# A change to a kernel

A Trainium2 kernel in raw Bass. Each change is traced through the code before it is run; then its result is given, and at the end why.

## The inputs

From the reference program:

~~~python
kernel_name = 'mk_lm_tower_d1_tok_ids768_r4_43e9fb'
~~~

The reference program's inputs, by name, type and shape:

~~~text
x: int32 [64, 128]
L0_tok_weight: float32 [50257, 192]
L0_attn_gate1: float32 []
L0_attn_in_proj_w: float32 [1030, 192]
L0_attn_conv_w: float32 [640, 4]
L0_attn_conv_b: float32 [640]
L0_attn_dt_bias: float32 [6]
L0_attn_A_log: float32 [6]
L0_attn_D: float32 [6]
L0_attn_norm_w: float32 [384]
L0_attn_out_proj_w: float32 [192, 384]
L0_ffn_Wsc: float32 [192, 4]
L0_ffn_bsc: float32 [4]
L0_ffn_W1c: float32 [4, 192, 768]
L0_ffn_b1c: float32 [4, 768]
L0_ffn_W2c: float32 [4, 768, 192]
L0_ffn_b2c: float32 [4, 192]
L0_ffn_Wsu: float32 [192, 4]
L0_ffn_bsu: float32 [4]
L0_ffn_W1u: float32 [4, 192, 768]
L0_ffn_b1u: float32 [4, 768]
L0_ffn_W2u: float32 [4, 768, 192]
L0_ffn_b2u: float32 [4, 192]
~~~

## The kernel

This version passes the check below. Parts that the changes do not touch are left out, as marked.

~~~python
from contextlib import ExitStack
import concourse.bass as bass
from concourse import mybir
F32 = mybir.dt.float32
I32 = mybir.dt.int32
BF16 = mybir.dt.bfloat16
ALU = mybir.AluOpType
ACT = mybir.ActivationFunctionType
AX = mybir.AxisListType
ds = bass.ds
P = 128
SEQS, L = 64, 128
NT = SEQS * L
# ... lines 14 to 27 left out
CAP = NT // NE
# ... lines 29 to 33 left out
TL = UT * P
TT = tuple((n // TL + NE + 1) // 2 for n in (NT, NT - CAP))
LEAST = (NT // (2 * TL), 1)
# ... lines 37 to 42 left out
PER = 4
EARLY = 8
FIRST = 2
# ... lines 46 to 63 left out
def wait(eng, sem, value):
    if not (isinstance(value, int) and value <= 0):
        eng.wait_ge(sem, value)
def wait_apart(eng, sem, value, marks):
    if not (isinstance(value, int) and value <= 0):
        eng.wait_ge(sem, value)
        if not isinstance(value, int):
            eng.sem_inc(marks, 1)
class Chain:
    def __init__(self, eng, sem, turn, steps):
        self.eng, self.sem, self.base, self.steps, self.n = eng, sem, turn * steps, steps, 0
    def __call__(self, ins, marks=None):
        self.n += 1
        ins.then_inc(self.sem, 1)
        if marks is None:
            self.eng.wait_ge(self.sem, self.base + self.n)
        else:
            wait_apart(self.eng, self.sem, self.base + self.n, marks)
# ... lines 82 to 84 left out
    def join(self, to=None):
        self.eng.wait_ge(self.sem, self.base + (self.n if to is None else to))
# ... lines 87 to 104 left out
def pipeline(body, turns=LAST_SSD + 1):
    for t in range(turns):
        body(t, *groups(t))
def build(nc, A, out):
    with ExitStack() as ctx:
# ... lines 110 to 138 left out
        turn_of = [sb(f"turn_of{m}", [1, 2, 2 * TT[m] + 2], I32) for m in range(2)]
# ... lines 140 to 142 left out
        trow = sb("trow", [1, 4, 2 * TT[0] + 2])
        slot_u = sb("slot_u", [P, SEQS], I32)
        iota = sb("iota", [1, 2 * TT[0] + 2])
# ... lines 146 to 185 left out
        st2, mv2 = sb("st2", [P, GS, 6], c=a), sb("mv2", [P, GS, 2], c=a)
        rstd2, shift2, minus2, var2 = (sb(n, [P, GS], c=a) for n in ("rstd2", "shift2", "minus2", "var2"))
        dl, el, pk = (sb(n, [P, 2 * GS, 2, NE], c=a) for n in ("dl", "el", "pk"))
        oh = sb("oh", [P, 2 * GS, 2, NE], c=a)
        m8, e8, s8 = (sb(n, [P, 2 * GS, 2], c=a) for n in ("m8", "e8", "s8"))
        dst = sb("dst", [P, 2 * GS, NE], c=a)
        dest = sb("dest", [P, 2 * GS], c=a)
        desti = sb("desti", [P, 2, 2 * GS], I32, c=a)
        a.close()
        ids, ids_s = sb("ids", [P, 2, UT, LINE], I32), sb("ids_s", [P, 2, UT, LINE], I32)
        xg = sb("xg", [P, 2, UT, 2 * D])
        w1a_t, w1b_t = sb("w1a_t", [P, 2, F]), sb("w1b_t", [P, 2, FH])
        fx_a, fx_b = sb("fx_a", [P, TL]), sb("fx_b", [P, TL])
        ht = sb("ht", [P, 2, FC, TL])
        osb, res = sb("osb", [P, 2, UT, D]), sb("res", [P, 2, UT, D])
        og = sb("og", [P, 2, UT, D])
        key, cmp_, eqk = sb("key", [P, NE, SEQS]), sb("cmp_", [P, NE, SEQS]), sb("eqk", [P, NE, SEQS])
        scn, tmp = sb("scn", [P, NE, SEQS]), sb("tmp", [P, NE, SEQS])
        thr, cand, tot, step, need = (sb(n, [P, NE]) for n in ("thr", "cand", "tot", "step", "need"))
        base, won, got, lost, above_n = (sb(n, [P, NE]) for n in ("base", "won", "got", "lost", "above_n"))
        cnt_s = sb("cnt_s", [P, NE], BF16)
        zero = sb("zero", [P, SEQS])
        drop = sb("drop", [P, SEQS])
        slotf = sb("slotf", [P, SEQS])
        NC = NE * SEQS + NE
        cnt_a, cnt_b, ones_b, lt_b = (sb(n, [P, w], BF16) for n, w in (("cnt_a", NC), ("cnt_b", NC), ("ones_b", P), ("lt_b", P)))
        w1a_u = sb("w1a_u", [P, NE * F])
        w1b_u = sb("w1b_u", [P, NE * FH])
        w2s_u = sb("w2s_u", [P, NE * FC * D])
        b1s_u, b2s_u = sb("b1s_u", [P, NE * FC]), sb("b2s_u", [P, NE * D])
        tp, mm0, mm1, sg0, sg1, cx, yb, misc = (bank(n) for n in ("tp", "mm0", "mm1", "sg0", "sg1", "cx", "yb", "misc"))
        mm = [mm0, mm1]
        def tile_bank(g, m):
            return (mm0, mm1, sg0, sg1, cx, yb, mm0, mm1)[m] if g == 0 else mm[m % 2]
        hid, outp = ((mm0, mm1), (sg0, sg1)), (cx, yb)
        PFC, OUTC = 0, 128
        s_ids, s_wa, s_wc, s_wu, s_fill = sem("token_ids"), sem("weights_a"), sem("weights_c"), sem("weights_u"), sem("lists_filled")
        s_clear = sem("fill_values")
        s_const, s_prep, s_pe_, s_sig = sem("constants"), sem("prepared"), sem("exp_a_log"), sem("exp_gate")
        s_idx, s_q, s_rd = sem("gather_index"), sem("quant_scale"), sem("rounded")
        s_gath = [sem(f"gathered{p}") for p in range(2)]
        s_vr = sem("var1_s")
        s_ve, s_rstd, s_rs1, s_xn, s_hx = sem("stats1"), sem("rstd1_s"), sem("norm1_s"), sem("xn_s"), sem("hx_s")
        s_tr1, s_xt = sem("transposed1"), sem("xt_s")
        s_mm, s_ci, s_cv, s_xbc, s_z = sem("projected"), sem("conv_started"), sem("conv_done"), sem("xbc_s"), sem("z_s")
        s_zc = sem("z_copied")
        s_nr2 = sem("norm2_s")
        s_dab, s_u, s_dt = sem("dt_abs"), sem("dt_exp"), sem("dt_s")
        s_side, s_sdc, s_sdt = sem("side_products"), sem("side_copied"), sem("side_transposed")
        s_ct, s_rows, s_sg, s_e, s_cx, s_xd, s_m, s_yp, s_yd, s_y2 = (sem(n) for n in (
            "step_sums", "step_sum_rows", "seg_sums", "decays", "cb_and_x", "xd_s", "mixed", "y_product", "y_read", "y_gated"))
        s_sq, s_sd, s_rs, s_o, s_h1, s_ve2, s_rstd2, s_xn2 = (sem(n) for n in (
            "y_squared", "side_values", "rms", "out_product", "h1_s", "stats2", "rstd2_s", "xn2_s"))
        s_d, s_el, s_oh, s_pf, s_dest = (sem(n) for n in (
            "logits", "router_exp", "one_hot", "prefixes", "dest_s"))
        s_st = [sem(f"stored{p}") for p in range(2)]
        s_sc = [sem(f"listed{p}") for p in range(2)]
        c_pool = sem("pool_chain")
        ch = {n: sem(f"chain_{n}") for n in STEPS}
        s_cmp, s_cnt, s_tab, s_slot = sem("compared"), sem("counted"), sem("tiles_listed"), sem("slots_found")
        s_su = [sem(f"listed_u{p}") for p in range(2)]
        s_dts, s_free = sem("dt_values"), sem("stage_a_done")
        s_early = sem("early_units_listed")
        marks_dve, marks_pe, marks_pool, marks_act, marks_sp = (
            sem(f"marks_{n}") for n in ("dve", "pe", "pool", "act", "sp"))
        c_setup, c_find = sem("chain_setup"), sem("chain_lists")
        block = ctx.enter_context(nc.Block())
        hr_by_seq = hr_dram[0:NT, :].rearrange("(b l) c -> l b c", l=L)
        s_mean, s_wot, s_wots, s_fused, s_wy = (sem(n) for n in (
            "route_means", "w_out_transposed", "w_out_turned", "route_fused", "route_weights"))
        s_xw, s_lg = sem("route_from_x"), sem("route_values")
        n_wa = 16 * 21
        n_w = 16 * (2 + 4 * NE)
        f_w, f_t, f_x, f_m1, f_ge, f_m2, f_r, f_o = (sem(n) for n in (
            "unit_weights", "unit_transposed", "unit_x", "unit_hidden_product", "unit_gelu", "tile_out_product",
            "unit_rest", "tile_out"))
        f_id, f_is, f_g, f_og, f_s = ([sem(f"{n}{v}") for v in range(2)] for n in (
            "unit_ids", "unit_ids_kept", "unit_gathered", "unit_out_gathered", "unit_scattered"))
        def turn_count(eng, m):
            return LEAST[m] + eng.value_load(turns_n[m][0:1, 0:1], min_val=0, max_val=TT[m] - LEAST[m])
# ... lines 266 to 276 stand in the diff
                return m, i, 0
            if m == 1 and isinstance(i, int) and i == 0:
                m, i = 0, before
            return m, i - 1, (v - lag) % 2
        def load_biases(eng, to, names, done):
            for dst_, name in zip(to, names):
                eng.dma_start(dst_[:, :], A[name]).then_inc(done, 16)
        def load_expert(eng, e, to, names, done):
            w1a_, w1b_, w2_ = to
            w1, w2 = (A[n] for n in names)
            eng.dma_start(w1a_[:, ds(e * F, F)], w1[ds(e, 1), 0:P, :].rearrange("e p f -> p (e f)")).then_inc(done, 16)
            for n in range(2):
                eng.dma_start(w1b_[n * DB:(n + 1) * DB, ds(e * FH, FH)],
                              w1[ds(e, 1), P:D, n * FH:(n + 1) * FH].rearrange("e p f -> p (e f)")).then_inc(done, 16)
            eng.dma_start(w2_[:, ds(e * FC * D, FC * D)].rearrange("p (c n) -> p c n", c=FC),
                          w2[ds(e, 1), :, :].rearrange("e (c p) n -> p (e c) n", p=P)).then_inc(done, 16)
        def experts_sp(sp, store):
            def lists_ready(m):
                sp.wait_ge(s_tab, m + 1)
                if m == 0:
                    sp.wait_ge(s_fill, 80)
                    for p in range(2):
                        sp.wait_ge(s_sc[p], listed(p, BATCHES))
                else:
                    for p in range(2):
                        sp.wait_ge(s_su[p], 16 * (LIST_V[p] * LIST_T + (1 - p) * (SEQS - sum(LIST_V) * LIST_T)))
            def load_ids(to, m, i, v, done):
                row = sp.value_load(turn_of[m][0:1, 0, ds(2 * i + v, 1)], min_val=0, max_val=NLIST - TL)
                rows = (list_c, list_u)[m][ds(row, TL), :].rearrange("(p t) o -> p t o", t=UT)
                sp.dma_start(to[:, v, :, :], rows).then_inc(done, 16)
            before = [0]
            def body(m, i, v, turn_):
                wait_apart(sp, f_g[v], 16 * UT * turn_, marks_sp)
                load_ids(ids, m, i, v, f_id[v])
                if not (isinstance(turn_, int) and turn_ < 1):
                    wait_apart(sp, f_s[v], 16 * UT * (turn_ - 1), marks_sp)
                    bm, bi, bv = unit_back(m, i, v, before[0], 2)
                    load_ids(ids_s, bm, bi, bv, f_is[v])
            sp.wait_ge(s_early, 1)
            sp.wait_ge(s_fill, 80)
            for p in range(2):
                sp.wait_ge(s_sc[p], listed(p, KNOWN))
            sp.wait_ge(s_mm, (XT + ZT) * NG)
            turn(0, 0, 0, body)
            store(LAST_SSD, *groups(LAST_SSD))
            store(NG + 2, *groups(NG + 2))
            turn(0, 1, 1, body)
            store(NG + 3, *groups(NG + 3))
            for i in range(FIRST, EARLY // 2):
                turn(0, i, i, body)
            lists_ready(0)
            before[0] = turns(sp, 0, EARLY // 2, 0, body)
            lists_ready(1)
            turn(1, 0, before[0], body)
            n = turns(sp, 1, 1, before[0], body)
            for v in range(2):
                wait_apart(sp, f_s[v], 16 * UT * (before[0] + n - 1), marks_sp)
                load_ids(ids_s, 1, n - 1, v, f_is[v])
        @block.sync
        def _(sp):
            sp.dma_start(xids[:, :], A["x_t"]).then_inc(s_ids, 16)
            for dst_, src in (
                (win_a[:, :], A["w_in"][0:P, :]), (win_b[0:DB, :], A["w_in"][P:D, :]), (win_b[DB:P, :], A["w_in"][P:D, :]),
                (cw[:, :, :], A["conv_w"].rearrange("(m p) k -> p m k", p=P)),
                (cb[:, :], A["conv_b"]),
                (nega[:, :], A["a_log"]), (dskip[:, :], A["d_skip"]),
                (nw[:, :], A["norm_w"]), (gate[:, :], A["gate"]),
                (wo[:, :, :], A["w_out"].rearrange("(m p) n -> p m n", p=P)),
                (wr_a[:, :], A["w_route"][0:P, :]), (wr_b[:, :], A["w_route"][P:D, :]),
                (wd_a[:, :], A["w_dt"][0:P, :]), (wd_b[:, :], A["w_dt"][P:D, :]),
                (wq[:, :], A["w_sq"]), (side_c[:, :], A["side_c"]), (b_route[:, :], A["b_route"]),
                (seg_c[:, :, :], A["seg_c"].rearrange("p (k n) -> p k n", k=2)),
                (w4[:, :], A["w4"]), (iota[:, :], A["iota"]), (base_e[:, :], A["base_e"]),
            ):
                sp.dma_start(dst_, src).then_inc(s_wa, 16)
            sp.wait_ge(s_clear, 1)
            sp.dma_start(hr_dram[NT:NT + P, :], zrow[:, :]).then_inc(s_fill, 16)
            sp.wait_ge(s_xn, 1)
            load_biases(sp, (b1s, b2s), ("b1c", "b2c"), s_wc)
            for e in range(NE):
# ... lines 357 to 365 left out
            def body(t, g1, g2, g3, g4, g5):
                if g5 is not None:
                    sp.wait_ge(s_xn2, g5 + 1)
                    if g2 is not None:
                        sp.wait_ge(s_ci, XT * g2 + 5)
                    sp.dma_start(hr_by_seq[:, GS * g5:GS * (g5 + 1), :], hr[:, g5 % 2, :, :]).then_inc(s_st[g5 % 2], 16)
            pipeline(body, LAST_SSD)
            experts_sp(sp, body)
        @block.gpsimd
        def _(pool):
# ... lines 376 to 421 left out
            def body(t, g1, g2, g3, g4, g5):
# ... lines 423 to 445 left out
                    nc.gpsimd.tensor_tensor(rs[:, :], sd[:, slot, :, MSR], neghalf[:, :], ALU.pow).then_inc(s_rs, 1)
                def route_y():
                    if g4 is None:
                        return
                    to = lgt[:, (g4 + 1) % RING, :, :]
                    pool.wait_ge(s_rs, g4 + 1)
                    route_link(nc.gpsimd.tensor_tensor(yw[:, :, :], sd[:, slot, :, R8:R8 + 2 * NE], by_row(rs[:, :]), ALU.mult))
                    pool.wait_ge(s_xw, g4 + 1)
                    route_link(nc.gpsimd.tensor_tensor(yw[:, :, :], yw[:, :, :], to, ALU.add))
                def route():
                    if g4 is None:
                        return
                    to = lgt[:, (g4 + 1) % RING, :, :]
                    route_link(nc.gpsimd.tensor_tensor(yw[:, :, :], yw[:, :, :], by_row(rstd2[:, :]), ALU.mult))
                    route_link(nc.gpsimd.tensor_tensor(to, yw[:, :, :], b_route[:, :].unsqueeze(1).broadcast_to([P, GS, 2 * NE]),
                                                       ALU.add))
                    route_link.end()
                    pool.sem_inc(s_lg, 1)
                def norm2():
                    if g4 is None:
                        return
                    pool.wait_ge(s_ve2, g4 + 1)
                    nc.gpsimd.tensor_tensor(rstd2[:, :], var2[:, :], neghalf[:, :], ALU.pow).then_inc(s_rstd2, 1)
                    pool.wait_ge(s_rstd2, g4 + 1)
                    nc.gpsimd.tensor_tensor(shift2[:, :], minus2[:, :], rstd2[:, :], ALU.mult).then_inc(s_nr2, 1)
                    route()
                def list_tokens(part=None):
                    of, g = listed_turn(t)
                    if of is None:
                        return
                    b, first = of
                    n, p = GS * (g + 1 - first), b % 2
                    if g == 0:
                        pool.wait_ge(s_fill, 80)
                    pool.wait_ge(s_dest, CREDIT + b + 1)
                    for j in range(n) if part is None else range(part * n // 2, (part + 1) * n // 2):
                        nc.gpsimd.indirect_dma_start(
                            out=list_c[:, :], out_offset=bass.IndirectOffsetOnAxis(ap=desti[:, p, j:j + 1], axis=0),
                            in_=tok[:, GS * first + j, :], in_offset=None).then_inc(s_sc[p], 16)
                if t > LAST_SSD:
                    return rms, route_y, norm2, list_tokens
                if t == LAST_SSD:
                    for p in range(2):
                        pool.wait_ge(s_st[p], CREDIT + 16 * (KNOWN - p))
                    pool.wait_ge(s_mm, (XT + ZT) * NG)
                    for v in range(2):
                        gather_unit(0, 0, v, 0)
                    gate_y(0)
                    gate_y(1)
                    rms()
                    route_y()
                    gate_y(2)
                    gate_y(3)
                    norm2()
                    list_tokens()
                    return
                gate_y(0)
                list_tokens(0)
                rms()
                gate_y(1)
                if t + 2 < NG:
                    gather(t + 2)
                route_x()
                route_y()
                gate_y(2)
                norm2()
                list_tokens(1)
                gate_y(3)
                if t + 1 < NG:
                    norm1(t + 1)
            def list_columns(p, columns):
                for c in columns:
                    nc.gpsimd.indirect_dma_start(
                        out=list_u[:, :], out_offset=bass.IndirectOffsetOnAxis(ap=slot_u[:, c:c + 1], axis=0),
                        in_=tok[:, c, :], in_offset=None,
                        bounds_check=NE * LIST - 1, oob_is_err=False).then_inc(s_su[p], 16)
            def list_dropped(i, p):
                c0 = i * sum(LIST_V) + p * LIST_V[0]
                list_columns(p, range(c0, c0 + LIST_V[p]))
            before = [0]
# ... lines 526 to 532 stand in the diff
                for t in range(UT):
                    nc.gpsimd.indirect_dma_start(
                        out=xg[:, v, t, :], out_offset=None, in_=rows,
                        in_offset=bass.IndirectOffsetOnAxis(ap=ids[:, v, t, 0:1], axis=0)).then_inc(f_g[v], 16)
            def gather_out(v, turn_):
                wait_apart(pool, f_is[v], 16 * (turn_ + 1), marks_pool)
                wait_apart(pool, f_r, 2 * turn_ + v - 1, marks_pool)
                for t in range(UT):
                    nc.gpsimd.indirect_dma_start(
                        out=og[:, v, t, :], out_offset=None, in_=out_rows,
                        in_offset=bass.IndirectOffsetOnAxis(ap=ids_s[:, v, t, 0:1], axis=0),
                        bounds_check=NT - 1, oob_is_err=False).then_inc(f_og[v], 16)
            def scatter_unit(v, turn_):
                wait_apart(pool, f_is[v], 16 * (turn_ + 1), marks_pool)
                for t in range(UT):
                    wait_apart(pool, f_o, UT * (2 * turn_ + v) + t + 1, marks_pool)
                    nc.gpsimd.indirect_dma_start(
                        out=out_rows, out_offset=bass.IndirectOffsetOnAxis(ap=ids_s[:, v, t, 0:1], axis=0),
                        in_=osb[:, v, t, :], in_offset=None, bounds_check=NT - 1, oob_is_err=False).then_inc(f_s[v], 16)
            def common_landed():
                for v in range(2):
                    wait_apart(pool, f_s[v], 16 * UT * before[0], marks_pool)
            def unit_body(m, i, v, turn_):
                gather_unit(m, i, v, turn_)
                back = turn_ - 2 + v
                if not (isinstance(back, int) and back < 0):
                    scatter_unit(1 - v, back)
            def listing(m, i, v, turn_):
                unit_body(m, i, v, turn_)
                list_dropped(i - LISTING, v)
            for g in range(2):
                gather(g)
            nc.gpsimd.iota(tok[:, :, :], pattern=[[L, SEQS], [0, LINE]], base=0, channel_multiplier=1)
            nc.gpsimd.memset(zrow[:, :], 0.0)
            norm1(0)
            nc.gpsimd.memset(fill[:, :], DUMMY).then_inc(s_clear, 1)
            pool.wait_ge(s_clear, 1)
            pipeline(body)
            rms, route_y, norm2, list_tokens = body(NG + 2, *groups(NG + 2))
            rms()
            route_y()
            unit_body(0, 1, 0, 1)
            norm2()
            gather_unit(0, 1, 1, 1)
            list_tokens()
            scatter_unit(0, 0)
            _, _, _, list_tokens = body(NG + 3, *groups(NG + 3))
            unit_body(0, 2, 0, 2)
            list_tokens()
            unit_body(0, 2, 1, 2)
            turn(0, 3, 3, unit_body)
            for p in range(2):
                wait_apart(pool, s_st[p], CREDIT + 16 * (NG // 2), marks_pool)
            with pool.Fori(4, LISTING) as i:
                turn(0, i, i, unit_body)
            unit_body(0, LISTING, 0, LISTING)
            wait_apart(pool, s_slot, 1, marks_pool)
            list_dropped(0, 0)
            list_columns(0, range(LIST_T * sum(LIST_V), SEQS))
            listing(0, LISTING, 1, LISTING)
            for i in range(LISTING + 1, LISTING + LIST_T):
                turn(0, i, i, listing)
            before[0] = turns(pool, 0, LISTING + LIST_T, 0, unit_body)
# ... lines 596 to 610 stand in the diff
            for v in range(2):
                gather_out(v, n - 1)
            for v in range(2):
                scatter_unit(v, n - 1)
            for v in range(2):
                wait_apart(pool, f_s[v], 16 * UT * n, marks_pool)
        @block.scalar
        def _(act):
            act.wait_ge(s_const, 1)
            nc.scalar.activation(rows_t[:, 0:1], ones[:, 0:1], ACT.Exp)
            def rounded(g):
                act.wait_ge(s_q, g + 1)
                wait(act, s_hx, g)
                for j in range(GS):
                    last = nc.scalar.activation(h0[:, j, :], gath[:, g % 2, j, :], ACT.Identity, bias=magic[:, 0:1],
                                                scale=q1[:, 2, j:j + 1])
                last.then_inc(s_rd, 1)
            def body(t, g1, g2, g3, g4, g5):
                def decays(j):
                    if g3 is None:
                        return
                    act.wait_ge(s_sg, GS * g3 + j + 1)
                    wait(act, s_m, GS * g3 + j - 1)
                    for n, bank_ in enumerate((sg0, sg1)):
                        last = nc.scalar.activation(dec[:, j % 2, HPB * n:HPB * (n + 1), :],
                                                    bank_[:, 0:HPB * P].rearrange("p (h s) -> p h s", h=HPB), ACT.Exp)
                    last.then_inc(s_e, 1)
                def start(m):
                    if g2 is None:
                        return
                    p = g2 % 2
                    if m == 0:
                        wait(act, s_yd, GS * (g2 - 1))
                    elif m == XT:
                        wait(act, s_y2, GS * (g2 - 1))
                    act.wait_ge(s_mm, (XT + ZT) * g2 + m + 1)
                    if m < XT:
                        nc.scalar.activation(xbc[:, p, m, :], tile_bank(g2, m)[:, :], ACT.Identity, bias=cb[:, m:m + 1],
                                             scale=cw[:, m, TAPS - 1:TAPS]).then_inc(s_ci, 1)
                    elif m == XT:
                        nc.scalar.copy(zs[:, p, m - XT, :], tile_bank(g2, m)[:, :]).then_inc(s_zc, 1)
                    else:
                        nc.scalar.activation(zs[:, p, m - XT, :], tile_bank(g2, m)[:, :], ACT.Silu).then_inc(s_zc, 1)
                def silus():
                    if g2 is None:
                        return
                    p = g2 % 2
                    act.wait_ge(s_cv, XT * (g2 + 1))
                    nc.scalar.activation(xbc[:, p, :, :], xbc[:, p, :, :], ACT.Silu).then_inc(s_xbc, 1)
                    act.wait_ge(s_zc, ZT * g2 + 1)
                    nc.scalar.activation(zs[:, p, 0, :], zs[:, p, 0, :], ACT.Silu).then_inc(s_z, 1)
                def sum_rows():
                    if g2 is None:
                        return
                    act.wait_ge(s_ct, g2 + 1)
                    sums_ = sg1[:, HPB * P:(HPB + 1) * P]
                    nc.scalar.activation(rows_t[:, :], sums_, ACT.Identity, bias=seg_c[:, 1, 6:7], scale=seg_c[:, 0, 6:7])
                    for n in range(2 * HPB):
                        last = nc.scalar.activation(rows_s[:, n // HPB, n % HPB, :], sums_, ACT.Identity,
                                                    bias=seg_c[:, 1, n:n + 1], scale=seg_c[:, 0, n:n + 1])
                    last.then_inc(s_rows, 1)
                def normed():
                    if g1 is None:
                        return
                    act.wait_ge(s_rs1, g1 + 1)
                    wait(act, s_tr1, 2 * g1)
                    for j in range(GS):
                        last = nc.scalar.activation(xn[:, j, :], h0[:, j, :], ACT.Identity, bias=shift1[:, g1 % 2, j:j + 1],
                                                    scale=rstd1[:, g1 % 2, j:j + 1])
                    last.then_inc(s_xn, 1)
                def with_rest():
                    if g1 is None:
                        return
                    wait(act, s_h1, 2 * (g1 - 3))
                    for j in range(GS):
                        last = nc.scalar.activation(hx[:, g1 % 4, j, :], h0[:, j, :], ACT.Identity,
                                                    bias=shift1[:, g1 % 2, j:j + 1], scale=more1[:, g1 % 2, j:j + 1])
                    last.then_inc(s_hx, 1)
                def normed2():
                    if g5 is None:
# ... lines 691 to 725 left out
                def exp_logits():
                    if batch(g5) is None:
                        return
                    b, first = batch(g5)
                    n = GS * (g5 + 1 - first)
# ... lines 731 to 780 left out
            pipeline(body)
# ... lines 782 to 792 left out
            def unit_body(m, i, v, turn_):
                unit = 2 * turn_ + v
                if not (isinstance(unit, int) and unit < 1):
# ... lines 796 to 799 left out
            normed2, squares, copy_side, exp_logits = body(NG + 2, *groups(NG + 2))
# ... lines 801 to 807 left out
            normed2, _, _, exp_logits = body(NG + 3, *groups(NG + 3))
# ... lines 809 to 813 left out
            turn(0, 2, 2, unit_body)
            turn(0, 3, 3, unit_body)
# ... lines 816 to 821 left out
            with act.Fori(4, NE + 4) as i:
                turn(0, i, i, unit_body)
# ... lines 824 to 827 left out
            turn(1, 0, before[0], unit_body)
# ... lines 829 to 831 left out
        def _(pe):
# ... lines 833 to 854 left out
            def body(t, g1, g2, g3, g4, g5):
# ... lines 856 to 920 left out
                def project(m):
# ... lines 922 to 928 left out
                    elif g2 == 0:
                        wait(pe, s_cv, m - 5)
                    elif m - 2 < XT:
# ... lines 932 to 967 left out
                def prefixes():
# ... lines 969 to 971 left out
                    b, first = of
                    n = GS * (g + 1 - first)
# ... lines 974 to 1037 left out
            pipeline(body)
# ... lines 1039 to 1041 left out
            def hidden_product(m, v, unit, between):
                def whole(c, first):
                    for n in range(2):
                        last = mmul(hid[n][c // 2][:, c % 2 * TL:(c % 2 + 1) * TL], w1a_t[:, v, (3 * n + c) * P:(3 * n + c + 1) * P],
                                    fx_a[:, :], start=first, stop=not first)
                    return last
                def halves(c, first):
                    for n in range(2):
                        r = slice(n * DB, (n + 1) * DB)
                        last = mmul(hid[n][c // 2][:, c % 2 * TL:(c % 2 + 1) * TL], w1b_t[r, v, c * P:(c + 1) * P],
                                    fx_b[r, :], start=first, stop=not first)
# ... lines 1053 to 1082 left out
            def unit_body(m, i, v, turn_, counts=(None,) * PER):
# ... lines 1084 to 1086 left out
                out = not (isinstance(unit, int) and unit < 2)
# ... lines 1088 to 1090 left out
                if not (isinstance(unit, int) and unit < 1):
# ... lines 1092 to 1113 left out
            side, side_back, out_product, prefixes = body(NG + 2, *groups(NG + 2))
# ... lines 1115 to 1127 left out
            _, _, _, prefixes = body(NG + 3, *groups(NG + 3))
# ... lines 1129 to 1131 left out
            turn(0, FIRST, FIRST, searching)
            turn(0, FIRST + 1, FIRST + 1, searching)
            pe.wait_ge(s_tab, 1)
            for i in range(FIRST + 2, SEARCHED):
                turn(0, i, i, searching)
# ... lines 1137 to 1139 left out
            turn(1, 0, before[0], unit_body)
# ... lines 1141 to 1147 left out
        def _(dve):
# ... lines 1149 to 1201 left out
            def body(t, g1, g2, g3, g4, g5):
# ... lines 1203 to 1347 left out
                def places():
# ... lines 1349 to 1351 left out
                    b, first = of
                    n, p, link = GS * (g + 1 - first), b % 2, Chain(dve, ch["place"], b, STEPS["place"])
# ... lines 1354 to 1427 left out
            def turn_table(m, counts):
# ... lines 1429 to 1442 left out
                at = slice(EARLY if m == 0 else 0, 2 * TT[m] + 2)
# ... lines 1444 to 1462 left out
                ts(turns_n[m][:, :], lst[:, 0, 0:1], MAGIC, float(LEAST[m]), ALU.subtract, ALU.subtract).then_inc(s_tab, 1)
# ... lines 1464 to 1545 left out
                tt(cnt(cnt_a), scn[:, :, :], eqk[:, :, :], ALU.subtract).then_inc(s_cmp, 1)
            def dropped():
                dve.wait_ge(s_cnt, BITS + 1)
                step_on(tt(tmp[:, :, :], counts, eb(need), ALU.is_lt))
                step_on(tt(tmp[:, :, :], tmp[:, :, :], eqk[:, :, :], ALU.mult))
                step_on(tt(tmp[:, :, :], tmp[:, :, :], cmp_[:, :, :], ALU.add))
                step_on(ts(tmp[:, :, :], tmp[:, :, :], -1.0, 1.0, ALU.mult, ALU.add))
                step_on(tt(tmp[:, :, :], tmp[:, :, :], by_e(ohc), ALU.mult))
                step_on(v.tensor_reduce(drop[:, :], tmp[:, :, :].rearrange("p e b -> p b e"), AX.X, ALU.add))
                step_on(tt(cmp_[:, :, :], by_e(ohu), drop[:, :].unsqueeze(1).broadcast_to([P, NE, SEQS]), ALU.mult))
                for e in range(NE):
                    last = v.tensor_tensor_scan(out=scn[:, e, :], data0=cmp_[:, e, :], data1=zero[:, :],
                                                initial=float(e * LIST // P), op0=ALU.add, op1=ALU.add)
                step_on(last)
                v.tensor_copy(cnt_a[:, NE * SEQS:NC], scn[:, :, SEQS - 1])
                v.tensor_copy(cnt(cnt_b), cmp_[:, :, :])
                tt(cnt(cnt_a), scn[:, :, :], cmp_[:, :, :], ALU.subtract).then_inc(s_cmp, 1)
            def slots():
                dve.wait_ge(s_cnt, BITS + RANKS)
                step_on(tt(tmp[:, :, :], counts, cmp_[:, :, :], ALU.mult))
                step_on(v.tensor_reduce(slotf[:, :], tmp[:, :, :].rearrange("p e b -> p b e"), AX.X, ALU.add))
                step_on(ts(drop[:, :], drop[:, :], -NO_SLOT, NO_SLOT, ALU.mult, ALU.add))
                step_on(tt(slotf[:, :], slotf[:, :], drop[:, :], ALU.add))
                v.tensor_copy(slot_u[:, :], slotf[:, :]).then_inc(s_slot, 1)
            def rest(m, i, v, turn_):
                e = dve.value_load(turn_of[m][0:1, 1, ds(2 * i + v, 1)], min_val=0, max_val=NE - 1)
                if m == 0:
                    dve.wait_ge(f_g[v], 16 * UT * (turn_ + 1))
                else:
                    dve.wait_ge(f_og[v], 16 * UT * (i + 1))
                wait_apart(dve, f_o, UT * (2 * turn_ + v - 1), marks_dve)
                tt(res[:, v, :, :], xg[:, v, :, 0:D] if m == 0 else og[:, v, :, :],
                   (b2s, b2s_u)[m][:, ds(e * D, D)].unsqueeze(1).broadcast_to([P, UT, D]), ALU.add).then_inc(f_r, 1)
            def finish_tile(v, turn_, t):
                unit = 2 * turn_ + v
                if t == 0:
                    wait(dve, f_s[v], 16 * UT * turn_)
                    dve.wait_ge(f_r, unit + 1)
                dve.wait_ge(f_m2, UT * unit + t + 1)
                tt(osb[:, v, t, :], outp[t][:, 0:D], res[:, v, t, :], ALU.add).then_inc(f_o, 1)
            def finish_tiles(v, turn_):
                for t in range(UT):
                    finish_tile(v, turn_, t)
            def common(m, i, v, turn_):
                finish_tiles(v, turn_ - 1)
                unit_weights(m, i if v == 0 else i + 1, 1 - v, 2 * turn_ + v + 1)
                rest(m, i, v, turn_)
            def rest_before(i, v):
                rest(0, i - 1 + v, 1 - v, i - 1 + v)
            def weights_after(i, v):
                unit_weights(0, i + v, 1 - v, 2 * i + v + 1)
            def searching(i, v):
                first = PER * (2 * (i - FIRST) + v - 1)
                search(first)
                if first > 0:
                    rest_before(i, v)
                search(first + 1)
                weights_after(i, v)
                search(first + 2)
                finish_tile(v, i - 1, 0)
                search(first + 3)
                finish_tile(v, i - 1, 1)
            def found(i, v):
                search(BITS - 2)
                rest_before(i, v)
                threshold()
                weights_after(i, v)
                finish_tiles(v, i - 1)
            def ranked(i, v):
                rest_before(i, v)
                dropped()
                weights_after(i, v)
                finish_tile(v, i - 1, 0)
                slots()
                finish_tile(v, i - 1, 1)
            def tabled(i, v):
                rest_before(i, v)
                weights_after(i, v)
                turn_table(1, misc[0:1, NE * SEQS:NC])
                finish_tiles(v, i - 1)
# ... lines 1626 to 1632 stand in the diff
                finish_tiles(v, turn_ - 1)
                unit_weights(m, i if v == 0 else i + 1, 1 - v, unit + 1)
                if not first:
                    rest(m, i - 1 + v, 1 - v, turn_ - 1 + v)
            pipeline(body)
            unit_weights(0, 0, 1, 1)
            rest(0, 0, 0, 0)
            side_read, logits, residual, stats2, pick, places = body(NG + 2, *groups(NG + 2))
            side_read()
            logits()
            rest(0, 0, 1, 0)
            residual(0)
            residual(1)
            stats2()
            pick()
            unit_weights(0, 1, 0, 2)
            finish_tiles(0, 0)
            places()
            rest(0, 1, 0, 1)
            unit_weights(0, 1, 1, 3)
            _, logits, _, _, pick, places = body(NG + 3, *groups(NG + 3))
            logits()
            pick()
            finish_tiles(1, 0)
            rest(0, 1, 1, 1)
            unit_weights(0, FIRST, 0, 4)
            places()
            dve.wait_ge(s_dest, CREDIT + BATCHES)
            dve.sem_inc(s_free, 1)
            v.memset(cnt_a[:, :], 0.0)
            v.memset(cnt_b[:, :], 0.0)
            v.memset(ones_b[:, :], 1.0)
            v.tensor_copy(lt_b[:, :], lt[:, :])
            v.memset(zero[:, :], 0.0)
            v.memset(og[:, :, :, :], 0.0)
            v.memset(step[:, :], 0.5)
            v.memset(thr[:, :], LEAST_KEY)
            v.memset(above_n[:, :], 0.0)
            v.memset(cand[:, :], LEAST_KEY + 0.5)
            v.memset(base[:, :], LEAST_KEY + 0.25)
            step_on(tt(key[:, :, :], by_e(ohc), confb, ALU.mult))
            step_on(stt(out=key[:, :, :], in0=by_e(ohc), scalar=1.0, in1=key[:, :, :], op0=ALU.subtract, op1=ALU.add))
            step_on(tt(cmp_[:, :, :], key[:, :, :], eb(cand), ALU.is_ge))
            row_counts().then_inc(s_cmp, 1)
            finish_tiles(0, 1)
            unit_weights(0, FIRST, 1, 5)
            rest(0, FIRST, 0, FIRST)
            turn_table(0, None)
            dve.wait_ge(s_tab, 1)
            searching(FIRST, 1)
            for i in range(FIRST + 1, FIRST + 3):
                for v_ in range(2):
                    searching(i, v_)
            searching(FIRST + 3, 0)
            found(FIRST + 3, 1)
            ranked(FIRST + 4, 0)
            tabled(FIRST + 4, 1)
            before[0] = turns(dve, 0, SEARCHED, 0, common)
            dve.wait_ge(s_tab, 2)
            dve.wait_ge(s_wu, n_w)
            turn(1, 0, before[0], unique)
            n = turns(dve, 1, 1, before[0], unique)
            finish_tiles(0, before[0] + n - 1)
            rest(1, n - 1, 1, before[0] + n - 1)
            finish_tiles(1, before[0] + n - 1)
_INS = ["x_t", "table", "w_in", "conv_w", "conv_b", "a_log", "d_skip", "norm_w", "gate", "w_out",
        "w_route", "w_dt", "w_sq", "side_c", "b_route", "seg_c", "w4", "iota", "base_e", "w1c", "w2c", "b1c", "b2c", "w1u", "w2u", "b1u", "b2u"]
def kernel(x, L0_tok_weight, L0_attn_gate1, L0_attn_in_proj_w, L0_attn_conv_w, L0_attn_conv_b, L0_attn_dt_bias,
           L0_attn_A_log, L0_attn_D, L0_attn_norm_w, L0_attn_out_proj_w, L0_ffn_Wsc, L0_ffn_bsc, L0_ffn_W1c, L0_ffn_b1c,
           L0_ffn_W2c, L0_ffn_b2c, L0_ffn_Wsu, L0_ffn_bsu, L0_ffn_W1u, L0_ffn_b1u, L0_ffn_W2u, L0_ffn_b2u):
    import numpy as np
    import concourse.bacc as bacc
    from concourse.bass_utils import run_bass_kernel_spmd as run
    def rows(v):
        return np.broadcast_to(np.asarray(v).reshape(1, -1), (P, np.asarray(v).size))
    def zeros(shape):
        return np.zeros(shape, np.float32)
    def columns(*parts):
        return np.concatenate([block for _, block in parts], axis=1)
    def sum_rows():
# ... lines 1713 to 1720 left out
    a = {
# ... lines 1722 to 1737 left out
        "iota": np.arange(2 * TT[0] + 2, dtype=np.float32).reshape(1, 2 * TT[0] + 2),
# ... lines 1739 to 1752 left out
~~~

## The check

Each version is built for the chip and then run in the instruction-level simulator with its race detector on. The run must end, and the outputs must be finite and agree with the reference within bounds. A version can fail by a data race, a semaphore race, a deadlock, NaN or inf, wrong values, a read of memory that it has not written, or a refusal by the build. The simulator fills memory that was never written with NaN and refuses most reads of bytes that still belong to an earlier tile.

## Change 1, to the kernel above

~~~diff
--- before.py
+++ after.py
@@ -266,11 +266,17 @@
         def turn(m, i, turn_, body):
             for v in range(2):
                 body(m, i, v, turn_)
+        def further(eng, m, i, n, body):
+            if i < LEAST[m]:
+                body(i)
+                further(eng, m, i + 1, n, body)
+            elif i < TT[m]:
+                with eng.If(n > i):
+                    body(i)
+                    further(eng, m, i + 1, n, body)
         def turns(eng, m, start, before, body):
             n = turn_count(eng, m)
-            with eng.Fori(start, TT[m]) as i:
-                with eng.If(i < n):
-                    turn(m, i, i if m == 0 else i + before, body)
+            further(eng, m, start, n, lambda i: turn(m, i, i if m == 0 else i + before, body))
             return n
         def unit_back(m, i, v, before, lag):
             if lag == 1 and v == 1:
@@ -526,7 +532,7 @@
             def gather_unit(m, i, v, turn_):
                 unit = 2 * turn_ + v
                 wait_apart(pool, f_id[v], 16 * (turn_ + 1), marks_pool)
-                if m == 0 or isinstance(i, int):
+                if m == 0 or (isinstance(i, int) and i == 0):
                     wait_apart(pool, f_r, unit - 1, marks_pool)
                 wait_apart(pool, f_t, unit - 1, marks_pool)
                 rows = hr_dram[0:KNOWN_ROWS, :] if isinstance(unit, int) and unit < EARLY else hr_dram[:, :]
@@ -596,15 +602,15 @@
             pool.wait_ge(s_tab, 2)
             turn(1, 0, before[0], unit_body)
             n1 = turn_count(pool, 1)
-            with pool.Fori(1, TT[1]) as i:
-                with pool.If(i < n1):
-                    gather_unit(1, i, 0, i + before[0])
-                    scatter_unit(1, i + before[0] - 2)
-                    common_landed()
-                    gather_out(0, i + before[0] - 1)
-                    gather_unit(1, i, 1, i + before[0])
-                    gather_out(1, i + before[0] - 1)
-                    scatter_unit(0, i + before[0] - 1)
+            def unique_turn(i):
+                gather_unit(1, i, 0, i + before[0])
+                scatter_unit(1, i + before[0] - 2)
+                common_landed()
+                gather_out(0, i + before[0] - 1)
+                gather_unit(1, i, 1, i + before[0])
+                gather_out(1, i + before[0] - 1)
+                scatter_unit(0, i + before[0] - 1)
+            further(pool, 1, 1, n1, unique_turn)
             n = before[0] + n1
             scatter_unit(1, n - 2)
             common_landed()
@@ -1626,7 +1632,7 @@
                 rest(0, i, v, i)
             def unique(m, i, v, turn_):
                 unit = 2 * turn_ + v
-                first = v == 0 and isinstance(i, int)
+                first = v == 0 and isinstance(i, int) and i == 0
                 if first:
                     wait_apart(dve, f_w, unit + 1, marks_dve)
                     unit_weights(m, i, v, unit)
~~~

### Trace

1. The hunks, in order.
- Hunk 1: a new `further`; `turns` drops `Fori(start, TT[m])` with `If(i < n)`. Bodies with `i < LEAST[m]` are emitted plainly, later ones inside nested `If(n > i)`. It reaches every engine that calls `turns`, and so all `f_*` semaphores, `ids`, `ids_s`, `xg`, `og`, `osb`, `res`, the weight tiles and the `hid`/`outp` banks.
- Hunk 2: `gather_unit`'s test for the `f_r` wait becomes `m == 0 or (isinstance(i, int) and i == 0)`.
- Hunk 3: Pool's unique loop becomes `unique_turn(i)` passed to `further(pool, 1, 1, n1, ...)`.
- Hunk 4: `first` in DVE's `unique` gains `and i == 0`.

2. Does `further` run the same set of turns? `turn_count` returns `LEAST[m] + eng.value_load(..., min_val=0, max_val=TT[m] - LEAST[m])`, so LEAST[m] <= n <= TT[m]. `LEAST = (NT // (2 * TL), 1)`. UT is not printed as a number, but `outp = (cx, yb)` is indexed by t in `range(UT)`, and `hid` packs two TL columns per bank. With UT = 2, TL = 256 and LEAST = (16, 1). NE is also left out; if NE is 4, TT = (18, 14).
For m=0, start 4 on SP: turns 4 to 15 run plainly, turn 16 under `n > 16`, turn 17 under `n > 17` inside it. With n=16 none of the conditional ones run; with n=17 only turn 16; with n=18 both. The old loop ran i in [4, n), the same set. A start above LEAST goes straight to the `elif` and is still right, and `i < TT[m]` ends the recursion. For m=1, start 1: LEAST is 1, so turn 1 is already under `n > 1`. With n=1 the outer branch skips all; with n=14 all 13 levels run. Nesting loses nothing, because n > i+1 implies n > i.

3. Is each body bound to the right i? The lambda takes i as its parameter, and `further` calls it while tracing. `before` in `turns` is a parameter, not the later list element. `unique_turn` reads `before[0]` at call time, after `before[0] = turns(pool, 0, ...)`. No late binding arises.

4. Is n ready before each test? `n = turn_count(eng, m)` precedes `further`, outside every If. Its guards stay: SP's `lists_ready(0)` and `lists_ready(1)` hold `sp.wait_ge(s_tab, m + 1)`, Pool has `pool.wait_ge(s_tab, 2)`, DVE has `dve.wait_ge(s_tab, 1)` and later `s_tab, 2`. The comparison takes the same kind of value as the old `i < n`, now against a Python integer.

5. The chief hazard is that i has become a Python int everywhere, and for m=0 so has `turn_`. Printed tests on that:
`gather_unit`: the old test skipped the `f_r` wait in the loop and kept it for turn (1, 0). If it returned at i=1, v=1, Pool would wait for `f_r` >= 2T+1-1 = 2T, where T = 1 + before. The 2T-th increment is the `rest` of unit 2T-1, which needs `f_og[1]` at 16*UT*i, from the preceding turn's output; `gather_out(1, T-1)` is issued only after this gather. That would be a cycle. The new condition is false for i=1, so the wait is absent as before, and true for i=0.

6. Is skipping that wait safe for `xg`? In m=1, `rest` reads `og`, not `xg`; only the transposes read `xg`, and `wait_apart(pool, f_t, unit - 1, marks_pool)` remains. At i=1, v=0 unit-1 = 2T-1 counts units through 2T-2, the last user of slot 0. The last `xg` reads by DVE, in m=0, are covered by the `f_r` waits of turn (1, 0): v=1 there has unit-1 = 2*before, so every common unit's `rest` is done.

7. `unique` on DVE: at (1, 0), v=0, `first` is true, with `f_w` wait and weights load. At i=1, v=0, int i would have made it true under the old test, repeating `unit_weights` and dropping `rest(1, 0, 1, T-1)`. The new test gives False, so the rest is issued. For v=1 it is False either way and `rest(1, i, 0, T)` follows. The final `rest(1, n - 1, 1, ...)` supplies the last unit. Counts of `f_r` are unchanged: two per turn.

8. `unit_back` already reads `isinstance(i, int) and i == 0`. For SP at (1, 1, v), lag 2, it gives (1, 0, v); at (1, 0, v) it gives (0, before-1, v). At (0, 16, v) it gives (0, 15, v). All match the looped form.

9. Constants in m=0. `rows = hr_dram[0:KNOWN_ROWS, :] if isinstance(unit, int) and unit < EARLY`: could a former dynamic turn now choose the partial view? EARLY = 8 means turns 0 to 3. Pool's `Fori(4, LISTING)` comes before its `turns`, so each unrolled unit is at least 8 and takes the full `hr_dram`. The tests `turn_ < 1` on SP and `back < 0` on Pool are False from turn 4 on.

10. `wait_apart` with an int: the `eng.wait_ge` stays and only `sem_inc(marks, 1)` goes. No printed line waits on any `marks_*` semaphore, so none can be starved. `wait_apart(sp, f_g[v], 16*UT*turn_)` at turn 16 is the number 512 where it was a register with that value. In m=1, `turn_ = i + before` is still runtime, so marks are still written there.

11. Pool's order in `unique_turn` is line for line the old body: gather 0, scatter 1 of T-2, `common_landed`, out-gather 0 of T-1, gather 1, out-gather 1, scatter 0 of T-1. At T = before+1, `scatter_unit(1, before-1)` is the last common unit, and `common_landed` waits for both `f_s` at 16*UT*before, so the out-gathers cannot pass common writes to `out_rows`. Afterwards `scatter_unit(1, n - 2)` follows. No DMA completion order is assumed from queue order, which matches the Trainium skill's statement on DMA engines that only completion semaphores order two dependent DMAs.

12. Indices. `turn_of[m]` has 2*TT[m]+2 entries; the largest reached is the prefetch at i+1 = TT[m], v=0, column 2*TT[m], inside. `ds(2 * i + v, 1)` with constants is legal. The expert index stays runtime with bounds 0 to NE-1.

13. Values held across branches: those computed inside an If are used inside it or deeper, and the code after uses `n` and `before[0]`, both loaded outside. More expressions exist per engine than before, so register pressure and code size rise; no printed line sets a limit. Tests on int `i` in the left-out parts of `unit_weights`, PE and ACT cannot be read.

14. Weighing up. Turn sets, waits, increments and addresses agree with the looped form on every printed path. The riskiest place is Pool's m=1 gather at i >= 1, closed by `isinstance(i, int) and i == 0`, with the matching `first` on DVE. What remains is a builder limit on deeply nested branches or registers, or an unseen type test. The forecast is a pass.

Verdict before the run: it passes the check (chance of passing: 80 in 100).

### Result

The version passed the check. It also gave the right result on a Trainium2 chip.

## Why change 1 passed

A near version deadlocked:

~~~text
DeadlockException: Deadlock detected!
simulate(): machine quiescent with 16 timeline(s) still parked — deadlock:
  Core 0: PL waits for DVE, DVE waits for PL.
  The program has branches, so an instruction said to be still to come may never run.
  Core 0: PL is stuck at I-4449 (EventSemaphore, just before kernel.py:540): unit_rest (Sem205) is 34 and must be >= 35. DVE I-25138 (TensorTensor, kernel.py:1583) would add 1, but comes 2 instructions after I-25137, where DVE is stuck; 14 more instructions would add to it.
  Core 0: DVE is stuck at I-25137 (EventSemaphore, just before kernel.py:1583): unit_out_gathered0 (Sem213) 
~~~

From that version to this one:

~~~diff
--- before.py
+++ after.py
@@ -533,5 +533,5 @@
                 unit = 2 * turn_ + v
                 wait_apart(pool, f_id[v], 16 * (turn_ + 1), marks_pool)
-                if m == 0 or isinstance(i, int):
+                if m == 0 or (isinstance(i, int) and i == 0):
                     wait_apart(pool, f_r, unit - 1, marks_pool)
                 wait_apart(pool, f_t, unit - 1, marks_pool)
@@ -1633,5 +1633,5 @@
             def unique(m, i, v, turn_):
                 unit = 2 * turn_ + v
-                first = v == 0 and isinstance(i, int)
+                first = v == 0 and isinstance(i, int) and i == 0
                 if first:
                     wait_apart(dve, f_w, unit + 1, marks_dve)
~~~

The place most likely to break is Pool's `gather_unit` in the unique turns, once `i` is a Python int there. The line that keeps it right is `if m == 0 or (isinstance(i, int) and i == 0):`. It keeps the `f_r` wait at turn (1, 0) and drops it from turn 1 on.

The near version kept that wait. Pool is stuck with `unit_rest` at 34, needing 35. From `unit - 1` = 35, the unit is 36, so v = 0 and `turn_` = 18. The 35th increment is then the rest of unit 34, which fits `before[0]` = 17 and `i` = 1. DVE issues it as `rest(1, 0, 0, 17)` after waiting for `f_og[0]` >= 16*UT. Only `gather_out(0, 17)` raises that, and in `unique_turn` it stands behind the blocked gather. This matches DVE parked on `unit_out_gathered0`. The values 17 and 1 are likely, inferred from the counts.

The second changed line, `first`, stops DVE from skipping `rest(1, i - 1, 1, ...)` at v = 0. The message's "14 more" fits that omission: 13 unrolled turns with one rest each plus the final one, if `TT[1]` is 14. How that fault would fail alone is not run.

The rule comes from the code and the message: a wait must not precede, on its own queue, the instruction that its increment depends on.

The trace in hindsight. The forecast was right. Step 5 decided it, with step 7 for `first`. Step 5 examined only v = 1; the message shows the cycle already closes at v = 0, where Pool needs 2T-1 and the missing increment waits on `f_og[0]`. Step 5 also says i "has become a Python int everywhere"; `pool.Fori(4, LISTING)` and `act.Fori(4, NE + 4)` still give a runtime `i`. Step 2 infers UT = 2 from printed uses and assumes NE = 4, and step 10 uses that UT; no printed line states either value, and "14 more" is consistent with them. Step 12's prefetch column rests on the left-out `unit_weights`. The result settles step 14's doubts about nesting, registers and unseen type tests for this build, and the chip run gave the right result too.

To carry over. When a runtime loop is unrolled in Python, check every `isinstance(i, int)` test that used to mean "the peeled turn": each one must also test the index, or waits return and work is dropped in later turns. Check both values of `v`, starting with the one issued first.
